# A change to a kernel

A Trainium2 kernel in Tile. Each change is traced through the code before it is run; then its result is given, and at the end why.

## The inputs

The reference program's inputs, by name, type and shape:

~~~text
x: float32 [2, 2048, 512]
ctx_768: float32 [2, 128, 384]
g_xattn: float32 [2]
g_ffn: float32 [2]
L0_xattn_Wq: float32 [512, 512]
L0_xattn_bq: float32 [512]
L0_xattn_Wkv: float32 [1024, 384]
L0_xattn_bkv: float32 [1024]
L0_xattn_Wo: float32 [512, 512]
L0_xattn_bo: float32 [512]
L0_ffn_w_router: float32 [512]
L0_ffn_W_qkv: float32 [1536, 512]
L0_ffn_W_out: float32 [512, 512]
L0_ffn_g1: float32 [512]
L0_ffn_g2: float32 [512]
L0_ffn_W1: float32 [1365, 512]
L0_ffn_W2: float32 [1365, 512]
L0_ffn_W3: float32 [512, 1365]
L1_xattn_Wq: float32 [512, 1024]
L1_xattn_Wk: float32 [384, 1024]
L1_xattn_Wv: float32 [384, 1024]
L1_xattn_Wo: float32 [1024, 512]
L1_xattn_bo: float32 [512]
L1_ffn_w1: float32 [2048, 512]
L1_ffn_conv_w: float32 [2048, 1, 3]
L1_ffn_conv_b: float32 [2048]
L1_ffn_w2: float32 [512, 2048]
~~~

## The kernel

This version passes the check below. Parts that the changes do not touch are left out, as marked.

~~~python
import math
from contextlib import ExitStack
import concourse.bass as bass
import concourse.tile as tile
from concourse import mybir
from concourse.bass import ds, ts
from concourse.masks import make_causal_mask, make_identity
from concourse._compat import with_exitstack
F32 = mybir.dt.float32
BF16 = mybir.dt.bfloat16
AF = mybir.ActivationFunctionType
ALU = mybir.AluOpType
AX = mybir.AxisListType
PSUM = bass.MemoryType.PSUM
P = 128
B, S, D = 2, 2048, 512
NT = B * S // P
TPB = S // P
BLK = 512
TB = BLK // P
NBLK = S // BLK
DC = D // P
M = 128
CC = 384 // P
H = 16
CAP = 256
DFF = 1365
NF = (DFF + P - 1) // P
HID = 2048
HC = HID // P
RND = 12582912.0
NEG = -1e30
def row_tiles(ap):
    return ap.rearrange("(c p) n -> p c n", p=P)
@with_exitstack
def flamingo_kernel(ctx: ExitStack, tc: tile.TileContext, a: dict, out: bass.AP):
    nc = tc.nc
    const = ctx.enter_context(tc.tile_pool(name="const", bufs=1))
    xres = ctx.enter_context(tc.tile_pool(name="xres", bufs=1))
    small = ctx.enter_context(tc.tile_pool(name="small", bufs=4))
    def psum_pool(stack, name, bufs):
        return stack.enter_context(tc.tile_pool(name=name, bufs=bufs, space=PSUM))
    ident = const.tile([P, P], F32, name="ident")
    make_identity(nc, ident)
    identb = const.tile([P, P], BF16, name="identb")
    nc.vector.tensor_copy(identb, ident)
    ones = const.tile([P, P], F32, name="ones")
    nc.gpsimd.memset(ones, 1.0)
    neghalf = const.tile([P, TB], F32, name="neghalf")
    nc.gpsimd.memset(neghalf, -0.5)
    graw = const.tile([P, 4], F32, name="graw")
    nc.sync.dma_start(out=graw[:, 0:2], in_=a["g_xattn"].partition_broadcast(P))
    nc.sync.dma_start(out=graw[:, 2:4], in_=a["g_ffn"].partition_broadcast(P))
    gate = const.tile([P, 4], F32, name="gate")
# ... lines 55 to 57 left out
    x = [xres.tile([P, D], F32, name=f"x{i}") for i in range(NT)]
    x_in = a["x"].rearrange("(n p) d -> n p d", p=P)
    def bcast_rows(psum, cols, mat):
        for j in range(cols.shape[1]):
            nc.tensor.transpose(
                psum[:, ts(j, P)], cols[:, j : j + 1].to_broadcast([P, P]), mat
            )
    def rsqrt(n, v, scale, eps, pool, name):
        t = pool.tile([P, n], F32, name=name + "_e", tag=f"rsq_e{n}")
        nc.vector.tensor_scalar(t, v, scale, eps, ALU.mult, ALU.add)
        r = pool.tile([P, n], F32, name=name, tag=f"rsq_r{n}")
        nc.gpsimd.tensor_tensor(r, t, neghalf[:, 0:n], ALU.pow)
        return r
    def ln_stats(tiles, name):
        n = len(tiles)
        st = small.tile([P, n, 6], F32, name=name + "_st", tag="ln_st")
        mv = small.tile([P, n, 2], F32, name=name + "_mv", tag="ln_mv")
        for i, t in enumerate(tiles):
            nc.vector.bn_stats(st[:, i, :], t)
            nc.vector.bn_aggr(mv[:, i, :], st[:, i, :])
        return mv, rsqrt(n, mv[:, :, 1], 1.0, 1e-5, small, name + "_rstd")
    def normalize(o, t, mv, rstd, i):
        nc.vector.tensor_scalar(
            o, t, mv[:, i, 0:1], rstd[:, i : i + 1], ALU.subtract, ALU.mult
        )
    def transpose_block(pool_ps, tag, tiles, evac):
        for d in range(DC):
            pt = pool_ps.tile([P, BLK], F32, name="ptr", tag=tag)
            for i, t in enumerate(tiles):
                nc.tensor.transpose(pt[:, ts(i, P)], t[:, ts(d, P)], ident)
            evac(d, pt)
    def softmax_rows(sc, n, width, pool, rowpool, out_tile):
        nmx = rowpool.tile([P, n], F32, name="nmx", tag=f"nmx{n}")
        nc.vector.tensor_reduce(nmx, sc, AX.X, ALU.max, negate=True)
        den = rowpool.tile([P, n], F32, name="den", tag=f"den{n}")
        for h in range(n):
            nc.scalar.activation(
                out_tile[:, h, :],
                sc[:, h, :],
                AF.Exp,
                bias=nmx[:, h : h + 1],
                accum_out=den[:, h : h + 1],
            )
        rden = rowpool.tile([P, n], F32, name="rden", tag=f"rden{n}")
        nc.vector.reciprocal(rden, den)
        nc.gpsimd.tensor_tensor(
            out_tile,
            out_tile,
            rden.unsqueeze(2).to_broadcast([P, n, width]),
            ALU.mult,
        )
    def cross_attention(L, nE, bias, g, load_x, after_block):
        E = nE * P
        dh = E // H
        hpc = P // dh
        cpg = 4 // hpc
        scale = 1.0 / math.sqrt(dh)
        with ExitStack() as st:
            w = st.enter_context(tc.tile_pool(name=L + "w", bufs=1))
            wq = w.tile([P, DC, E], F32, name=L + "wq")
            wo = w.tile([P, nE, D], F32, name=L + "wo")
            bo = w.tile([P, D], F32, name=L + "bo")
            kbd = w.tile([P, B, nE, hpc, M], F32, name=L + "kbd")
            nc.gpsimd.memset(kbd, 0.0)
            v = w.tile([P, B, E], F32, name=L + "v")
            if bias:
                bq = w.tile([P, nE], F32, name=L + "bq")
                bk = w.tile([P, nE], F32, name=L + "bk")
            with ExitStack() as st0:
                wkv = st0.enter_context(tc.tile_pool(name=L + "wkv", bufs=1))
                ps0 = psum_pool(st0, L + "ps0", 2)
                ctxT = wkv.tile([P, CC, B * M], F32, name=L + "ctxT")
                nc.sync.dma_start(out=ctxT, in_=row_tiles(a["ctxT"]))
                wk = wkv.tile([P, CC, E], F32, name=L + "wk")
                nc.sync.dma_start(out=wk, in_=row_tiles(a[L + "WkT"]))
                wv = wkv.tile([P, CC, E], F32, name=L + "wv")
                nc.sync.dma_start(out=wv, in_=row_tiles(a[L + "WvT"]))
                if bias:
                    nc.sync.dma_start(out=bq, in_=a[L + "bq"])
                    nc.sync.dma_start(out=bk, in_=a[L + "bk"])
                    bv = wkv.tile([P, E], F32, name=L + "bv")
                    nc.sync.dma_start(out=bv, in_=a[L + "bv"].partition_broadcast(P))
                load_x(0)
                nc.sync.dma_start(out=wq, in_=row_tiles(a[L + "WqT"]))
                nc.sync.dma_start(out=wo, in_=row_tiles(a[L + "WoT"]))
                nc.sync.dma_start(out=bo, in_=a[L + "bo"].partition_broadcast(P))
                for i in range(1, B * NBLK):
                    load_x(i)
                nc.vector.tensor_scalar(bo, bo, g, None, ALU.mult)
                for e in range(nE):
                    pk = ps0.tile([P, B * M], F32, name="pk", tag="pk")
                    for c in range(CC):
                        nc.tensor.matmul(
                            pk,
                            wk[:, c, ts(e, P)],
                            ctxT[:, c, :],
# ... lines 154 to 156 left out
                    for h in range(hpc):
                        r = slice(h * dh, (h + 1) * dh)
                        src = pk[r, :].rearrange("p (b m) -> p b m", b=B)
                        if bias:
                            nc.vector.tensor_scalar(
                                kbd[r, :, e, h, :], src, bk[r, e : e + 1], None, ALU.add
                            )
                        else:
                            nc.vector.tensor_copy(kbd[r, :, e, h, :], src)
                for b in range(B):
                    for n in range(E // 512):
                        pv = ps0.tile([P, 512], F32, name="pv", tag="pv")
                        for c in range(CC):
                            nc.tensor.matmul(
                                pv,
                                ctxT[:, c, ts(b, M)],
# ... lines 173 to 175 left out
                            )
                        if bias:
                            nc.vector.tensor_tensor(
                                v[:, b, ts(n, 512)], pv, bv[:, ts(n, 512)], ALU.add
                            )
                        else:
                            nc.scalar.copy(v[:, b, ts(n, 512)], pv)
            act = st.enter_context(tc.tile_pool(name=L + "act", bufs=2))
            row = st.enter_context(tc.tile_pool(name=L + "row", bufs=8))
            ps_mm = psum_pool(st, L + "ps_mm", 2)
            ps_sc = psum_pool(st, L + "ps_sc", 2)
            ps_tp = psum_pool(st, L + "ps_tp", 2)
            ps_o = psum_pool(st, L + "ps_o", 2)
            def front(b, blk):
                t0 = b * TPB + blk * TB
                tiles = [x[t0 + i] for i in range(TB)]
                mv, rstd = ln_stats(tiles, L + "ln")
                xn = []
                for i, t in enumerate(tiles):
                    o = act.tile([P, D], F32, name="xn", tag="xn", bufs=TB)
                    normalize(o, t, mv, rstd, i)
                    xn.append(o)
                    nc.gpsimd.tensor_tensor(t, t, bo, ALU.add)
                xnT = act.tile([P, DC, BLK], F32, name="xnT", tag="xnT")
                transpose_block(
                    ps_mm, "mm", xn, lambda d, pt: nc.scalar.copy(xnT[:, d, :], pt)
                )
                return xnT
            def queries(xnT, grp):
                qT = act.tile([P, cpg, BLK], F32, name="qT", tag="qT")
                for c in range(cpg):
                    e = grp * cpg + c
                    pq = ps_mm.tile([P, BLK], F32, name="pq", tag="mm")
                    for d in range(DC):
                        nc.tensor.matmul(
                            pq,
                            wq[:, d, ts(e, P)],
                            xnT[:, d, :],
                            start=(d == 0),
                            stop=(d == DC - 1),
                        )
                    if bias:
                        nc.vector.tensor_scalar(
                            qT[:, c, :], pq, bq[:, e : e + 1], scale, ALU.add, ALU.mult
                        )
                    else:
                        nc.vector.tensor_scalar(qT[:, c, :], pq, scale, None, ALU.mult)
                return qT
            def scores(b, qT, grp, t):
                sc = ps_sc.tile([P, 4, M], F32, name="sc", tag="sc")
                for c in range(cpg):
                    e = grp * cpg + c
                    nc.tensor.matmul(
                        sc[:, c * hpc : (c + 1) * hpc, :],
                        qT[:, c, ts(t, P)],
                        kbd[:, b, e, :, :],
                        start=True,
                        stop=True,
                    )
                A = act.tile([P, 4, M], F32, name="A", tag="A", bufs=4)
                softmax_rows(sc, 4, M, act, row, A)
                return A
            def transposed(A, AT, t):
                tp = ps_tp.tile([P, 4, P], F32, name="tp", tag="tp")
                for h in range(4):
                    nc.tensor.transpose(tp[:, h, :], A[:, h, :], ident)
                nc.vector.tensor_copy(AT[:, :, ts(t, P)], tp)
            def values(b, AT, OT, grp):
                for c in range(cpg):
                    po = ps_o.tile([P, BLK], F32, name="po", tag="o")
                    for h in range(hpc):
                        hd = grp * 4 + c * hpc + h
                        nc.tensor.matmul(
                            po[h * dh : (h + 1) * dh, :],
                            v[:, b, ts(hd, dh)],
                            AT[:, c * hpc + h, :],
                            start=True,
                            stop=True,
                        )
                    nc.scalar.copy(OT[:, grp * cpg + c, :], po)
            def back(b, blk, OT):
                for i in range(TB):
                    t = x[b * TPB + blk * TB + i]
                    pp = ps_mm.tile([P, D], F32, name="pp", tag="mm")
                    for e in range(nE):
                        nc.tensor.matmul(
                            pp,
                            OT[:, e, ts(i, P)],
                            wo[:, e, :],
                            start=(e == 0),
                            stop=(e == nE - 1),
                        )
                    nc.vector.scalar_tensor_tensor(t, pp, g, t, ALU.mult, ALU.add)
                return after_block(b, blk, act, ps_tp, ps_o)
            LAG = 2
            blocks = [(b, blk) for b in range(B) for blk in range(NBLK)]
            xnT = front(*blocks[0])
            qT = queries(xnT, 0)
            later = []
            for n, (b, blk) in enumerate(blocks):
                OT = act.tile([P, nE, BLK], F32, name="OT", tag="OT", bufs=1)
                As, AT, next_xnT, next_qT = {}, {}, None, None
                for u in range(4 * TB + LAG):
                    if u < 4 * TB:
                        grp, t = divmod(u, TB)
                        if t == 0 and grp > 0:
                            qT = next_qT
                        As[u] = scores(b, qT, grp, t)
                        if t == 0 and grp == 2 and n + 1 < len(blocks):
                            next_xnT = front(*blocks[n + 1])
                        if t == 1 and grp < 3:
                            next_qT = queries(xnT, grp + 1)
                        elif t == 1 and next_xnT is not None:
                            next_qT = queries(next_xnT, 0)
                    if u >= LAG:
                        grp, t = divmod(u - LAG, TB)
                        if t == 0:
                            AT[grp] = act.tile([P, 4, BLK], F32, name="AT", tag="AT")
                        transposed(As.pop(u - LAG), AT[grp], t)
                        if t == TB - 1:
                            values(b, AT.pop(grp), OT, grp)
                    if later:
                        later.pop(0)()
                for work in later:
                    work()
                later = back(b, blk, OT)
                xnT, qT = next_xnT, next_qT
            for work in later:
                work()
    sel_stack = ExitStack()
    selp = sel_stack.enter_context(tc.tile_pool(name="selp", bufs=1))
    rank = selp.tile([P, NT], F32, name="rank")
    score = selp.tile([P, NT], F32, name="score")
    keep_mul = selp.tile([P, NT], F32, name="keep_mul")
    keep_add = selp.tile([P, NT], F32, name="keep_add")
    xs = [selp.tile([P, D], F32, name=f"xs{i}") for i in range(4)]
    iota_p = selp.tile([P, 2], F32, name="iota_p")
    nc.gpsimd.iota(
        iota_p,
        pattern=[[P, 2]],
        base=0,
        channel_multiplier=1,
        allow_small_or_imprecise_dtypes=True,
    )
    with tc.tile_pool(name="router", bufs=1) as rp:
        w_router = rp.tile([P, D], F32, name="w_router")
        nc.sync.dma_start(out=w_router, in_=a["w_router"].partition_broadcast(P))
        iota_r = rp.tile([P, CAP], F32, name="iota_r")
        nc.gpsimd.iota(
            iota_r,
            pattern=[[1, CAP]],
            base=0,
            channel_multiplier=0,
            allow_small_or_imprecise_dtypes=True,
        )
        before = rp.tile([P, P], F32, name="before")
        nc.gpsimd.memset(before, 1.0)
        nc.gpsimd.affine_select(
            out=before,
            in_=before,
# ... lines 336 to 341 left out
        after = rp.tile([P, P], F32, name="after")
        nc.gpsimd.memset(after, 1.0)
        nc.gpsimd.affine_select(
            out=after,
            in_=after,
# ... lines 347 to 352 left out
        def load_x(i):
            for t in range(i * TB, (i + 1) * TB):
                nc.sync.dma_start(out=x[t], in_=x_in[t])
        def router(b, blk, act, ps_tp, ps_o):
            t0 = b * TPB + blk * TB
            mv, rstd = ln_stats([x[t0 + i] for i in range(TB)], "ln2")
            for i in range(TB):
                t = t0 + i
                xn = act.tile([P, D], F32, name="xn2", tag="xn2", bufs=2)
                normalize(xn, x[t], mv, rstd, i)
                nc.vector.scalar_tensor_tensor(
                    xn, xn, 1.0, w_router, ALU.mult, ALU.mult,
                    accum_out=score[:, t : t + 1],
                )
            tt = slice(t0, t0 + TB)
            nc.vector.tensor_scalar(keep_mul[:, tt], rstd, gf[0], None, ALU.mult)
            nc.vector.scalar_tensor_tensor(
                keep_add[:, tt], mv[:, :, 0], -1.0, keep_mul[:, tt], ALU.mult, ALU.mult
            )
            nc.vector.tensor_scalar(keep_mul[:, tt], keep_mul[:, tt], 1.0, None, ALU.add)
            return ranks(b, blk, ps_tp, ps_o)
        sb, cnt = {}, {}
        def ranks(b, blk, ps_tp, ps_o):
            done, end = blk * BLK, (blk + 1) * BLK
            def own(t):
                return score[:, b * TPB + t : b * TPB + t + 1]
            def count(t, lo, hi, op, k):
                junk = rp.tile([P, S], BF16, name="junk", tag="junk", bufs=2)
                nc.vector.tensor_scalar(
                    junk[:, lo:hi], sb[b][:, lo:hi], own(t), None, op, ALU.add,
                    accum_out=cnt[b][:, t, k : k + 1],
                )
            def spread():
                if blk == 0:
                    sb[b] = rp.tile([P, S], F32, name="sb", tag="sb")
                    cnt[b] = rp.tile([P, TPB, 7], F32, name="cnt", tag="cnt")
                    nc.gpsimd.memset(cnt[b], 0.0)
                pb = ps_tp.tile([P, BLK], F32, name="pb", tag="tp")
                bcast_rows(pb, score[:, ds(b * TPB + blk * TB, TB)], ident)
                nc.scalar.copy(sb[b][:, done:end], pb)
            def new(t):
                lo, hi = t * P, (t + 1) * P
                if lo > 0:
                    count(t, 0, lo, ALU.is_ge, 0)
                if hi < end:
                    count(t, hi, end, ALU.is_gt, 1)
                jd = rp.tile([P, 2, P], BF16, name="jd", tag="jd", bufs=2)
                for k, (op, m) in enumerate(((ALU.is_ge, before), (ALU.is_gt, after))):
                    nc.vector.scalar_tensor_tensor(
                        jd[:, k, :], sb[b][:, lo:hi], own(t), m, op, ALU.mult,
                        accum_out=cnt[b][:, t, 2 + k : 3 + k],
                    )
            def add_up():
                nc.vector.tensor_reduce(rank[:, ts(b, TPB)], cnt[b], AX.X, ALU.add)
                gather(b, ps_o)
            work = [spread]
            work += [
                lambda t=t: count(t, done, end, ALU.is_gt, 3 + blk - t // TB)
                for t in range(blk * TB)
            ]
            work += [lambda t=t: new(t) for t in range(blk * TB, (blk + 1) * TB)]
            return work + [add_up] if blk == NBLK - 1 else work
        def gather(b, ps_o):
            pg = [ps_o.tile([P, D], F32, name=f"pg{r}", tag="o") for r in range(2)]
            for t in range(TPB):
                oh = rp.tile([P, CAP], F32, name="oh", tag="oh", bufs=3)
                nc.vector.tensor_scalar(
                    oh, iota_r, rank[:, b * TPB + t : b * TPB + t + 1], None, ALU.is_equal
                )
                for r in range(2):
                    nc.tensor.matmul(
                        pg[r],
                        oh[:, ts(r, P)],
                        x[b * TPB + t],
                        start=(t == 0),
                        stop=(t == TPB - 1),
                    )
            for r in range(2):
                nc.scalar.copy(xs[b * 2 + r], pg[r])
        cross_attention("L0_", D // P, True, gx[0], load_x, router)
    with ExitStack() as st:
        AHEAD = 3
        wst = st.enter_context(tc.tile_pool(name="wst", bufs=AHEAD))
        keepp = st.enter_context(tc.tile_pool(name="keepp", bufs=1))
        w13 = {}
        def load_ffn(f):
            n = min(P, DFF - f * P)
            w1c = wst.tile([P, DC, P], F32, name="w1c", tag="w1c")
# ... lines 441 to 443 left out
            w2c = wst.tile([P, DC, P], F32, name="w2c", tag="w2c")
# ... lines 445 to 447 left out
            w3c = wst.tile([P, D], F32, name="w3c", tag="w3c")
            nc.sync.dma_start(out=w3c[:n, :], in_=a["W3T"][ds(f * P, n), :])
            w13[f] = (w1c, w2c, w3c)
        g1 = keepp.tile([P, DC], F32, name="g1")
        nc.sync.dma_start(out=g1, in_=a["g1"])
        g2 = keepp.tile([P, DC], F32, name="g2")
        nc.sync.dma_start(out=g2, in_=a["g2"])
        xa = [keepp.tile([P, D], F32, name=f"xa{i}") for i in range(4)]
        def wide(name):
            return keepp.tile([P, DC, BLK], F32, name=name, tag="wide", bufs=2)
        def rms_block(tiles, gcol, dst, pool, ps, tag, name):
            ss = pool.tile([P, 4], F32, name=name + "_ss", tag="rms_ss")
            hn = [pool.tile([P, D], F32, name="hn", tag="hn", bufs=4) for _ in tiles]
# ... lines 461 to 463 left out
            for i, t in enumerate(tiles):
                nc.vector.tensor_scalar(hn[i], t, r[:, i : i + 1], None, ALU.mult)
            transpose_block(
                ps,
                tag,
                hn,
                lambda d, pt: nc.vector.tensor_scalar(
                    dst[:, d, :], pt, gcol[:, d : d + 1], None, ALU.mult
                ),
            )
        with ExitStack() as sa:
            w = sa.enter_context(tc.tile_pool(name="w_attn", bufs=1))
            act = sa.enter_context(tc.tile_pool(name="act_attn", bufs=1))
            row = sa.enter_context(tc.tile_pool(name="row_attn", bufs=8))
            ps_mm = psum_pool(sa, "s2_mm", 2)
            ps_sc = psum_pool(sa, "s2_sc", 2)
            ps_tp = psum_pool(sa, "s2_tp", 2)
            ps_o = psum_pool(sa, "s2_o", 2)
            wqkv = w.tile([P, DC, 3 * D], F32, name="wqkv")
            for n in range(3):
# ... lines 484 to 486 left out
            wout = w.tile([P, DC, D], F32, name="wout")
# ... lines 488 to 490 left out
            mask = w.tile([P, 2 * P], F32, name="mask")
            nc.gpsimd.memset(mask[:, 0:P], 0.0)
            make_causal_mask(nc, mask[:, P:], NEG)
            mv, rstd = ln_stats(xs, "ln_sel")
            for i in range(4):
                normalize(xs[i], xs[i], mv, rstd, i)
            hT = wide("hT")
            rms_block(xs, g1, hT, act, ps_tp, "tp", "rms1")
            v2 = act.tile([P, 4, D], F32, name="v2")
            for i in range(4):
                pv = ps_mm.tile([P, D], F32, name="pv2", tag="mm")
                for d in range(DC):
                    nc.tensor.matmul(
                        pv,
                        hT[:, d, ts(i, P)],
                        wqkv[:, d, ds(2 * D, D)],
                        start=(d == 0),
                        stop=(d == DC - 1),
                    )
                nc.scalar.copy(v2[:, i, :], pv)
            OT = wide("OT2")
            for c in range(DC):
                kbs = act.tile([P, B, 4, CAP], F32, name="kb", tag="kb", bufs=2)
                nc.gpsimd.memset(kbs, 0.0)
                qc = act.tile([P, BLK], F32, name="qc", tag="qc", bufs=2)
                pq, pk = [ps_mm.tile([P, BLK], F32, name=n, tag="mm") for n in ("pq2", "pk2")]
                for pt, e in ((pq, c), (pk, DC + c)):
                    for d in range(DC):
                        nc.tensor.matmul(
                            pt,
                            wqkv[:, d, ts(e, P)],
                            hT[:, d, :],
                            start=(d == 0),
                            stop=(d == DC - 1),
                        )
                nc.vector.tensor_scalar(qc, pq, 1.0 / math.sqrt(D // H), None, ALU.mult)
                for h in range(4):
                    r = slice(32 * h, 32 * h + 32)
                    nc.scalar.copy(
                        kbs[r, :, h, :], pk[r, :].rearrange("p (b k) -> p b k", b=B)
                    )
                for b in range(B):
                    kb = kbs[:, b]
                    ps = ps_sc.tile([P, 4, P], F32, name="ps_q0", tag="sc")
                    nc.tensor.matmul(
                        ps,
                        qc[:, ds(b * CAP, P)],
                        kb[:, :, 0:P],
                        start=True,
                        stop=True,
                    )
                    A0 = act.tile([P, 4, P], F32, name="A0", tag="A0", bufs=2)
                    nc.vector.tensor_tensor(
                        A0,
                        ps,
                        mask[:, P:].unsqueeze(1).to_broadcast([P, 4, P]),
                        ALU.add,
                    )
                    softmax_rows(A0, 4, P, act, row, A0)
                    AT0 = act.tile([P, 4, P], F32, name="AT0", tag="AT0", bufs=2)
                    tp = ps_tp.tile([P, 4, P], F32, name="tp0", tag="tp")
                    for h in range(4):
                        nc.tensor.transpose(tp[:, h, :], A0[:, h, :], ident)
                    nc.vector.tensor_copy(AT0, tp)
                    AT1 = act.tile([P, 2, 4, P], F32, name="AT1", tag="AT1", bufs=2)
                    for j in range(2):
                        ps = ps_sc.tile([P, 2, CAP], F32, name="ps_q1", tag="sc")
                        nc.tensor.matmul(
                            ps,
                            qc[:, ds(b * CAP + P, P)],
                            kb[:, ts(j, 2), :],
                            start=True,
                            stop=True,
                        )
                        A1 = act.tile([P, 2, CAP], F32, name="A1", tag="A1", bufs=2)
                        nc.vector.tensor_tensor(
                            A1,
                            ps,
                            mask.unsqueeze(1).to_broadcast([P, 2, CAP]),
                            ALU.add,
                        )
                        softmax_rows(A1, 2, CAP, act, row, A1)
                        tp = ps_tp.tile([P, 2, 2, P], F32, name="tp1", tag="tp")
                        for kt in range(2):
                            for h in range(2):
                                nc.tensor.transpose(
                                    tp[:, kt, h, :], A1[:, h, ts(kt, P)], ident
                                )
                        nc.scalar.copy(AT1[:, :, ts(j, 2), :], tp)
                    po = ps_o.tile([P, CAP], F32, name="po2", tag="o")
                    for h in range(4):
                        r = slice(32 * h, 32 * h + 32)
                        hd = ts(c * 4 + h, 32)
                        nc.tensor.matmul(
                            po[r, 0:P], v2[:, 2 * b, hd], AT0[:, h, :], start=True, stop=True
                        )
                        for kt in range(2):
                            nc.tensor.matmul(
                                po[r, P:],
                                v2[:, 2 * b + kt, hd],
                                AT1[:, kt, h, :],
                                start=(kt == 0),
                                stop=(kt == 1),
                            )
                    nc.scalar.copy(OT[:, c, ts(b, CAP)], po)
            for i in range(4):
                pp = ps_mm.tile([P, D], F32, name="pp2", tag="mm")
                for c in range(DC):
                    nc.tensor.matmul(
                        pp,
                        OT[:, c, ts(i, P)],
                        wout[:, c, :],
                        start=(c == 0),
                        stop=(c == DC - 1),
                    )
                nc.scalar.copy(xa[i], pp)
                nc.vector.tensor_tensor(xs[i], pp, xs[i], ALU.add)
            h2T = wide("h2T")
            rms_block(xs, g2, h2T, act, ps_tp, "tp", "rms2")
        with ExitStack() as sf:
            act = sf.enter_context(tc.tile_pool(name="act_ffn", bufs=3))
            ps_u = psum_pool(sf, "s2_u", 2)
            ps_acc = psum_pool(sf, "s2_acc", 1)
            acc = [ps_acc.tile([P, D], F32, name=f"acc{i}") for i in range(4)]
            gT = {}
            def down(f):
                n = min(P, DFF - f * P)
                for i in range(4):
                    nc.tensor.matmul(
                        acc[i],
                        gT[f][:n, ts(i, P)],
                        w13[f][2][:n, :],
                        start=(f == 0),
                        stop=(f == NF - 1),
                    )
            for f in range(NF):
                n = min(P, DFF - f * P)
                pu = ps_u.tile([P, BLK], F32, name="pu", tag="u")
                pw = ps_u.tile([P, BLK], F32, name="pw", tag="w")
# ... lines 630 to 638 left out
                su = act.tile([P, BLK], F32, name="su", tag="su")
                nc.scalar.activation(su[:n, :], pu[:n, :], AF.Silu)
                gT[f] = act.tile([P, BLK], F32, name="gT", tag="gT")
# ... lines 642 to 649 left out
        with ExitStack() as ss:
            act = ss.enter_context(tc.tile_pool(name="act_sc", bufs=2))
            ps_b = psum_pool(ss, "s2_b", 2)
            ps_s = psum_pool(ss, "s2_s", 4)
            for n in range(B * NBLK):
                b = n // NBLK
                pb = ps_b.tile([P, BLK], F32, name="prank", tag="prank")
                bcast_rows(pb, rank[:, ts(n, TB)], ident)
                oh = act.tile([P, 2, BLK], F32, name="ohT", tag="ohT")
# ... lines 659 to 662 left out
                for i in range(TB):
# ... lines 664 to 671 left out
                    pd = ps_s.tile([P, D], F32, name="pd", tag="pd")
# ... lines 673 to 687 left out
    with ExitStack() as st:
        w = st.enter_context(tc.tile_pool(name="w4", bufs=1))
        w1q = w.tile([P, DC, HID], BF16, name="w1q")
        w2q = w.tile([P, HC, D], BF16, name="w2q")
        cw = w.tile([P, HC, 3], F32, name="cw")
        nc.sync.dma_start(out=cw, in_=a["conv_w"])
        cb = w.tile([P, HC], F32, name="cb")
        nc.sync.dma_start(out=cb, in_=a["conv_b"])
        step = w.tile([P, 2], F32, name="step")
        finstep = w.tile([P, 1], F32, name="finstep")
        with ExitStack() as sq:
            raw = sq.enter_context(tc.tile_pool(name="raw4", bufs=8))
            tmp = sq.enter_context(tc.tile_pool(name="tmp4", bufs=2))
# ... lines 701 to 707 left out
            ):
                wr, sums = [], small.tile([P, 4], F32, name="wsum", tag="wsum")
                for n in range(4):
                    t = raw.tile([P, HID], F32, name="wr", tag="wr")
# ... lines 712 to 714 left out
                    junk = tmp.tile([P, HID], F32, name="wq", tag="wq")
                    nc.scalar.activation(junk, t, AF.Abs, accum_out=sums[:, n : n + 1])
                    wr.append(t)
                tot = ps.tile([P, 4], F32, name="wtot", tag="wtot")
                nc.tensor.matmul(tot, ones, sums, start=True, stop=True)
                mean = small.tile([P, 1], F32, name="wmean", tag="wmean")
# ... lines 721 to 724 left out
                sw = small.tile([P, 1], F32, name="wscale", tag="wscale")
                nc.vector.reciprocal(sw, mean)
                nc.vector.reciprocal(step[:, k : k + 1], sw)
                for n in range(4):
                    q = tmp.tile([P, HID], F32, name="wq", tag="wq")
# ... lines 730 to 734 left out
        act = st.enter_context(tc.tile_pool(name="act4", bufs=2))
        row = st.enter_context(tc.tile_pool(name="row4", bufs=4))
        ps_h = psum_pool(st, "s4_h", 2)
        ps_tp = psum_pool(st, "s4_tp", 2)
        ps_o = psum_pool(st, "s4_o", 2)
        def quant_scale(mx, name):
            m = row.tile([P, TB], F32, name=name + "m", tag="qm")
            nc.vector.tensor_scalar(m, mx, 1e-5, None, ALU.max)
            s = row.tile([P, TB], F32, name=name + "s", tag="qs")
            nc.vector.reciprocal(s, m)
            nc.vector.tensor_scalar(s, s, 127.0, None, ALU.mult)
            inv = row.tile([P, TB], F32, name=name + "i", tag="qi")
            nc.vector.reciprocal(inv, s)
            return s, inv
        def quantize_rows(b, blk, xiT, inv_b):
# ... lines 750 to 752 left out
            mx = row.tile([P, TB], F32, name="mx4", tag="mx4")
            xn = []
            for i, t in enumerate(tiles):
                o = act.tile([P, D], F32, name="xn4", tag="xn4", bufs=TB)
# ... lines 757 to 764 left out
            for i, o in enumerate(xn):
                nc.vector.tensor_scalar(o, o, s[:, i : i + 1], RND, ALU.mult, ALU.add)
                q = act.tile([P, D], BF16, name="xi4", tag="xi4", bufs=TB)
# ... lines 768 to 770 left out
            for d in range(DC):
                pt = ps_tp.tile([P, BLK], BF16, name="pt4", tag="tp")
# ... lines 773 to 775 left out
            pb = ps_tp.tile([P, BLK], F32, name="pb4", tag="tp")
            bcast_rows(pb, inv, ident)
            nc.scalar.copy(inv_b[:, col], pb)
        for b in range(B):
            xiT = act.tile([P, DC, S + 2], BF16, name="xiT", tag="xiT", bufs=1)
            inv_b = act.tile([P, S + 2], F32, name="inv_b", tag="inv_b", bufs=1)
# ... lines 782 to 786 left out
            for blk in range(NBLK):
                t0 = blk * BLK
                amax = act.tile([P, BLK], F32, name="amax", tag="amax")
                hs = []
                for c in range(HC):
                    ph = ps_h.tile([P, 2 * BLK], F32, name="ph", tag="ph")
# ... lines 793 to 801 left out
                    u = act.tile([P, BLK + 2], F32, name="u", tag="u", bufs=3)
# ... lines 803 to 805 left out
                    h = act.tile([P, BLK], F32, name="h", tag="h", bufs=HC + 2)
# ... lines 807 to 820 left out
                    else:
                        ha = act.tile([P, BLK], F32, name="ha", tag="ha")
# ... lines 823 to 825 left out
                pm = ps_tp.tile([P, TB, P], F32, name="pm", tag="tp")
                for i in range(TB):
                    nc.tensor.transpose(pm[:, i, :], amax[:, ts(i, P)], ident)
                mx = row.tile([P, TB], F32, name="mxh", tag="mx4")
                nc.vector.tensor_reduce(mx, pm, AX.X, ALU.max)
                s, inv = quant_scale(mx, "hq")
                fin = row.tile([P, TB], F32, name="fin", tag="fin")
                nc.vector.tensor_scalar(fin, inv, finstep, None, ALU.mult)
                pb = ps_tp.tile([P, BLK], F32, name="ps4", tag="tp")
                bcast_rows(pb, s, ident)
                s_b = act.tile([P, BLK], F32, name="s_b", tag="s_b")
                nc.scalar.copy(s_b, pb)
                hq = []
                for c in range(HC):
                    nc.gpsimd.tensor_tensor(hs[c], hs[c], s_b, ALU.mult)
                    q = act.tile([P, BLK], BF16, name="hq", tag="hq", bufs=HC + 2)
                    nc.vector.tensor_scalar(q, hs[c], RND, RND, ALU.add, ALU.subtract)
                    hq.append(q)
                for i in range(TB):
                    t = b * TPB + blk * TB + i
                    po = ps_o.tile([P, D], F32, name="po4", tag="o")
# ... lines 847 to 860 left out
    def con(v):
        return np.ascontiguousarray(v)
    def col(v, n):
        return con(np.asarray(v).reshape(n, P).T)
# ... lines 865 to 897 left out
def kernel(**inputs):
# ... lines 899 to 902 left out
    for name, v in laid_out(inputs).items():
        arrays[f"in_{name}"] = v
        aps[name] = nc.dram_tensor(
            f"in_{name}", v.shape, mybir.dt.from_np(v.dtype), kind="ExternalInput"
        ).ap()
    out = nc.dram_tensor("out_x", (B * S, D), F32, kind="ExternalOutput").ap()
# ... lines 909 to 913 left out
~~~

## The check

Each version is built for the chip and then run in the instruction-level simulator with its race detector on. The run must end, and the outputs must be finite and agree with the reference within bounds. A version can fail by a data race, a semaphore race, a deadlock, NaN or inf, wrong values, a read of memory that it has not written, or a refusal by the build. The simulator fills memory that was never written with NaN and refuses most reads of bytes that still belong to an earlier tile. Tile gives a tile its slot at its first write; tiles of one tag take their slots in the order in which the code first writes them, while other ready work may be reordered; a deadlock over slots is found when the kernel is built.

## Change 1, to the kernel above

~~~diff
--- before.py
+++ after.py
@@ -110,15 +110,13 @@
         E = nE * P
         dh = E // H
         hpc = P // dh
-        cpg = 4 // hpc
         scale = 1.0 / math.sqrt(dh)
         with ExitStack() as st:
             w = st.enter_context(tc.tile_pool(name=L + "w", bufs=1))
             wq = w.tile([P, DC, E], F32, name=L + "wq")
             wo = w.tile([P, nE, D], F32, name=L + "wo")
             bo = w.tile([P, D], F32, name=L + "bo")
-            kbd = w.tile([P, B, nE, hpc, M], F32, name=L + "kbd")
-            nc.gpsimd.memset(kbd, 0.0)
+            kT = w.tile([P, B, nE, M], F32, name=L + "kT")
             v = w.tile([P, B, E], F32, name=L + "v")
             if bias:
                 bq = w.tile([P, nE], F32, name=L + "bq")
@@ -154,15 +152,13 @@
                             start=(c == 0),
                             stop=(c == CC - 1),
                         )
-                    for h in range(hpc):
-                        r = slice(h * dh, (h + 1) * dh)
-                        src = pk[r, :].rearrange("p (b m) -> p b m", b=B)
-                        if bias:
-                            nc.vector.tensor_scalar(
-                                kbd[r, :, e, h, :], src, bk[r, e : e + 1], None, ALU.add
-                            )
-                        else:
-                            nc.vector.tensor_copy(kbd[r, :, e, h, :], src)
+                    src = pk.rearrange("p (b m) -> p b m", b=B)
+                    if bias:
+                        nc.vector.tensor_scalar(
+                            kT[:, :, e, :], src, bk[:, e : e + 1], None, ALU.add
+                        )
+                    else:
+                        nc.vector.tensor_copy(kT[:, :, e, :], src)
                 for b in range(B):
                     for n in range(E // 512):
                         pv = ps0.tile([P, 512], F32, name="pv", tag="pv")
@@ -183,9 +179,9 @@
             act = st.enter_context(tc.tile_pool(name=L + "act", bufs=2))
             row = st.enter_context(tc.tile_pool(name=L + "row", bufs=8))
             ps_mm = psum_pool(st, L + "ps_mm", 2)
-            ps_sc = psum_pool(st, L + "ps_sc", 2)
-            ps_tp = psum_pool(st, L + "ps_tp", 2)
-            ps_o = psum_pool(st, L + "ps_o", 2)
+            ps_sc = psum_pool(st, L + "ps_sc", 4)
+            ps_tp = psum_pool(st, L + "ps_tp", 1)
+            ps_o = psum_pool(st, L + "ps_o", 1)
             def front(b, blk):
                 t0 = b * TPB + blk * TB
                 tiles = [x[t0 + i] for i in range(TB)]
@@ -201,58 +197,58 @@
                     ps_mm, "mm", xn, lambda d, pt: nc.scalar.copy(xnT[:, d, :], pt)
                 )
                 return xnT
-            def queries(xnT, grp):
-                qT = act.tile([P, cpg, BLK], F32, name="qT", tag="qT")
-                for c in range(cpg):
-                    e = grp * cpg + c
-                    pq = ps_mm.tile([P, BLK], F32, name="pq", tag="mm")
-                    for d in range(DC):
+            def queries(xnT, e):
+                qT = act.tile([P, BLK], F32, name="qT", tag="qT", bufs=3)
+                pq = ps_mm.tile([P, BLK], F32, name="pq", tag="mm")
+                for d in range(DC):
+                    nc.tensor.matmul(
+                        pq,
+                        wq[:, d, ts(e, P)],
+                        xnT[:, d, :],
+                        start=(d == 0),
+                        stop=(d == DC - 1),
+                    )
+                if bias:
+                    nc.vector.tensor_scalar(
+                        qT, pq, bq[:, e : e + 1], scale, ALU.add, ALU.mult
+                    )
+                else:
+                    nc.vector.tensor_scalar(qT, pq, scale, None, ALU.mult)
+                return qT
+            def scores(b, qT, e):
+                sc = [ps_sc.tile([P, TB, M], F32, name="sc", tag="sc") for _ in range(hpc)]
+                for t in range(TB):
+                    for h in range(hpc):
+                        r = slice(h * dh, (h + 1) * dh)
                         nc.tensor.matmul(
-                            pq,
-                            wq[:, d, ts(e, P)],
-                            xnT[:, d, :],
-                            start=(d == 0),
-                            stop=(d == DC - 1),
-                        )
-                    if bias:
-                        nc.vector.tensor_scalar(
-                            qT[:, c, :], pq, bq[:, e : e + 1], scale, ALU.add, ALU.mult
-                        )
-                    else:
-                        nc.vector.tensor_scalar(qT[:, c, :], pq, scale, None, ALU.mult)
-                return qT
-            def scores(b, qT, grp, t):
-                sc = ps_sc.tile([P, 4, M], F32, name="sc", tag="sc")
-                for c in range(cpg):
-                    e = grp * cpg + c
+                            sc[h][:, t, :],
+                            qT[r, ts(t, P)],
+                            kT[r, b, e, :],
+                            start=True,
+                            stop=True,
+                        )
+                return sc
+            def probabilities(sc):
+                A = act.tile([P, TB, M], F32, name="A", tag="A", bufs=4)
+                softmax_rows(sc, TB, M, act, row, A)
+                return A
+            def transposed(A, AT):
+                tp = ps_tp.tile([P, TB, P], F32, name="tp", tag="tp")
+                for t in range(TB):
+                    nc.tensor.transpose(tp[:, t, :], A[:, t, :], ident)
+                nc.vector.tensor_copy(AT, tp.rearrange("p t n -> p (t n)"))
+            def values(b, AT, OT, e):
+                po = ps_o.tile([P, BLK], F32, name="po", tag="o")
+                for h in range(hpc):
+                    hd = e * hpc + h
                     nc.tensor.matmul(
-                        sc[:, c * hpc : (c + 1) * hpc, :],
-                        qT[:, c, ts(t, P)],
-                        kbd[:, b, e, :, :],
+                        po[h * dh : (h + 1) * dh, :],
+                        v[:, b, ts(hd, dh)],
+                        AT[h],
                         start=True,
                         stop=True,
                     )
-                A = act.tile([P, 4, M], F32, name="A", tag="A", bufs=4)
-                softmax_rows(sc, 4, M, act, row, A)
-                return A
-            def transposed(A, AT, t):
-                tp = ps_tp.tile([P, 4, P], F32, name="tp", tag="tp")
-                for h in range(4):
-                    nc.tensor.transpose(tp[:, h, :], A[:, h, :], ident)
-                nc.vector.tensor_copy(AT[:, :, ts(t, P)], tp)
-            def values(b, AT, OT, grp):
-                for c in range(cpg):
-                    po = ps_o.tile([P, BLK], F32, name="po", tag="o")
-                    for h in range(hpc):
-                        hd = grp * 4 + c * hpc + h
-                        nc.tensor.matmul(
-                            po[h * dh : (h + 1) * dh, :],
-                            v[:, b, ts(hd, dh)],
-                            AT[:, c * hpc + h, :],
-                            start=True,
-                            stop=True,
-                        )
-                    nc.scalar.copy(OT[:, grp * cpg + c, :], po)
+                nc.scalar.copy(OT[:, e, :], po)
             def back(b, blk, OT):
                 for i in range(TB):
                     t = x[b * TPB + blk * TB + i]
@@ -266,7 +262,7 @@
                             stop=(e == nE - 1),
                         )
                     nc.vector.scalar_tensor_tensor(t, pp, g, t, ALU.mult, ALU.add)
-                return after_block(b, blk, act, ps_tp, ps_o)
+                return after_block(b, blk, act, ps_tp, ps_mm)
             LAG = 2
             blocks = [(b, blk) for b in range(B) for blk in range(NBLK)]
             xnT = front(*blocks[0])
@@ -275,25 +271,27 @@
             for n, (b, blk) in enumerate(blocks):
                 OT = act.tile([P, nE, BLK], F32, name="OT", tag="OT", bufs=1)
                 As, AT, next_xnT, next_qT = {}, {}, None, None
-                for u in range(4 * TB + LAG):
-                    if u < 4 * TB:
-                        grp, t = divmod(u, TB)
-                        if t == 0 and grp > 0:
-                            qT = next_qT
-                        As[u] = scores(b, qT, grp, t)
-                        if t == 0 and grp == 2 and n + 1 < len(blocks):
-                            next_xnT = front(*blocks[n + 1])
-                        if t == 1 and grp < 3:
-                            next_qT = queries(xnT, grp + 1)
-                        elif t == 1 and next_xnT is not None:
-                            next_qT = queries(next_xnT, 0)
+                for u in range(H + LAG):
+                    if u < H:
+                        e, h = divmod(u, hpc)
+                        if h == 0:
+                            if e > 0:
+                                qT = next_qT
+                            sc = scores(b, qT, e)
+                            if e == nE // 2 and n + 1 < len(blocks):
+                                next_xnT = front(*blocks[n + 1])
+                        As[u] = probabilities(sc[h])
+                        if h == 1:
+                            if e < nE - 1:
+                                next_qT = queries(xnT, e + 1)
+                            elif next_xnT is not None:
+                                next_qT = queries(next_xnT, 0)
                     if u >= LAG:
-                        grp, t = divmod(u - LAG, TB)
-                        if t == 0:
-                            AT[grp] = act.tile([P, 4, BLK], F32, name="AT", tag="AT")
-                        transposed(As.pop(u - LAG), AT[grp], t)
-                        if t == TB - 1:
-                            values(b, AT.pop(grp), OT, grp)
+                        e, h = divmod(u - LAG, hpc)
+                        AT[h] = act.tile([P, BLK], F32, name="AT", tag="AT", bufs=2 * hpc)
+                        transposed(As.pop(u - LAG), AT[h])
+                        if h == hpc - 1:
+                            values(b, [AT.pop(i) for i in range(hpc)], OT, e)
                     if later:
                         later.pop(0)()
                 for work in later:
~~~

### Trace

1. The diff, in order.
 - Header: `cpg` goes. `kbd` `[P, B, nE, hpc, M]` and its memset give way to `kT` `[P, B, nE, M]`.
 - Keys: the per-head copy becomes one write of `kT[:, :, e, :]` from `pk`.
 - PSUM pools: `ps_sc` 2 to 4, `ps_tp` 2 to 1, `ps_o` 2 to 1, `ps_mm` stays 2.
 - `queries`: `qT` is now `[P, BLK]`, tag `qT`, bufs 3.
 - `scores`: `hpc` tiles of tag `sc`, with `dh`-row operands. `probabilities` is split off.
 - `transposed` and `values`: one `AT` of `[P, BLK]` per head, and `po` under tag `o`.
 - `back`: `after_block(b, blk, act, ps_tp, ps_mm)` in place of `ps_o`.
 - Main loop: `u` counts heads, and `AT` has bufs `2 * hpc`.

2. Constants. The printed call is `cross_attention("L0_", D // P, True, gx[0], load_x, router)`. So nE = 4, E = 512, dh = 512/16 = 32, hpc = 128/32 = 4. `H + LAG` = 18 trips, and e runs 0 to 3. The old `cpg` was 1 and has no remaining use in the new text.

3. Does `kT` hold every byte that is read? `pk` is `[P, 256]`, and its view `p (b m) -> p b m` is `[128, 2, 128]`. The destination `kT[:, :, e, :]` is `[128, 2, 128]`. For e = 0..3 all of `kT` is written. The bias is `bk[:, e : e + 1]`, one value per partition, and partition 32h+j of chunk e is head 4e+h, as before. VectorE reads PSUM and writes SBUF, which is legal. The zero fill was needed only because the full-K matmul mixed heads. With K limited to 32 rows no zero block is read, so dropping the memset leaves no unwritten read.

4. Are the new matmuls legal and correct? For h = 3, `r` = 96..127: lhsT is `qT[96:128, ts(t, P)]`, `[32, 128]`, and rhs is `kT[96:128, b, e, :]`, `[32, 128]`. Both start at partition 96. The output `sc[3][:, t, :]` is `[128, 128]` fp32, 512 bytes inside a 2048-byte bank. The Trainium skill's TensorE page allows row tiles at 0/32/64/96. The sum over 32 rows is head 4e+3's dot product, which the zero-padded `kbd` also gave.

5. Do different row tiles meet in one bank? The PSUM page of the Trainium skill says that TensorE writes from different row tiles into one bank × quadrant collide. Here row tile h writes only `sc[h]`. Each `sc` tile is 4·128·4 = 2048 bytes, one bank. The four are first written at t = 0 in order h = 0..3, so they hold four different slots. Within `sc[h]` the writes for t = 0..3 come from the same row tile. For e = 1 slot h gets `sc[h]` again, after its readers release it. No collision is found.

6. Do the `sc` slots deadlock? At u = 0, `scores` takes all four. `probabilities(sc[0])` to `probabilities(sc[3])` follow at u = 0, 1, 2, 3. At u = 4 the next four are written, with every reader of the earlier ones already in the code. No cycle comes from this tag.

7. `qT`: `queries(xnT, 1)` runs at u = 1 and `scores` uses it at u = 4. At u = 13 (e = 3, h = 1) `queries(next_xnT, 0)` runs, and `next_xnT` was made at u = 8 (`e == nE // 2`). At most two are live against three slots. On the last block `next_xnT` is None and the branch is skipped.

8. `A`, `AT` and `OT`. `A` of head u is read at u + 2, so at most three are live in four slots. `transposed(As.pop(0), AT[0])` is at u = 2: `tp[:, t, :]` is media by query for tile t, and `tp` flattened is `[128, 512]`, matching `AT`. `values` comes at u = 5, 9, 13 and 17, with four `AT` tiles read and eight slots. `po[h * dh : (h + 1) * dh, :]` takes K = 128 from `v[:, b, ts(4e + h, 32)]`, so every row group is used and only the column tile moves. At u = 17, `OT[:, 3, :]` is written, before `back` reads it.

9. Softmax: `softmax_rows(sc, TB, M, act, row, A)` has n = 4 and width 128. `sc[h][:, t, :]` is one query row over 128 media, so maximum and sum are per query and head. `nmx`, `den` and `rden` have tags of n = 4, and every column is written.

10. `ps_tp` with one slot: `transposed` writes `tp` and then copies it. `spread` writes `pb` under the same tag `tp` and copies it at once. No tile of the tag stays open over another, so one slot delays but does not block.

11. What does the new argument of `after_block` do? The callee is `router(b, blk, act, ps_tp, ps_o)`, which returns `ranks(b, blk, ps_tp, ps_o)`, whose `add_up` calls `gather(b, ps_o)`. The parameter now is the pool `ps_mm`. `gather` is not in the diff and still reads `ps_o.tile([P, D], F32, name=f"pg{r}", tag="o") for r in range(2)`. So pool `L0_ps_mm` receives tiles under two tags: `mm` (`ptr`, `pq`, `pp`) and `o` (`pg0`, `pg1`).

12. Do two tags of one pool share its two slots? Slots are shared among tiles of the same tag, so each tag has its own `bufs` slots. The later feed-forward section agrees: `ps_u` with bufs 2 and tags `u` and `w` takes four banks, and `ps_acc` with four names at bufs 1 takes four, exactly eight. Thus `ps_mm` now needs 2 for `mm` and 2 for `o`, four banks.

13. The bank total, with all four pools open in `st`:
 - `ps_mm`: 2 + 2 = 4.
 - `ps_sc`: 4 slots of 2048 bytes = 4.
 - `ps_tp`: 1.
 - `ps_o`: 1, for `po`.
 That is 10 banks, or 20 KiB per partition. The Trainium skill's PSUM page gives 8 banks, 16 KiB. `ps0` lies in `st0`, closed before, so nothing else counts. Before the change the sum was 2 + 2 + 2 + 2 = 8, because `pg` and `po` shared tag `o` in `ps_o`. The header counts 2 + 4 + 1 + 1 = 8 look complete, but they leave out the moved `pg` pair.

14. Is `gather` reached in the build? At blk = 3, `work + [add_up]` is returned for b = 0 and for b = 1. The loops are Python loops, so the call is traced during the build. The pop loop or `for work in later` always runs it.

15. Weighing. The row-tiled scores, the removed zero fill, the loop indices and the slot lifetimes close. The PSUM demand of ten banks against eight depends on no schedule and is met before any instruction is simulated. The forecast is that the build finds no space for the PSUM pools of the cross-attention section.

Verdict before the run: the build refuses it (chance of passing: 4 in 100).

### Result

The version was refused by the build.

~~~text
ValueError: Not enough space for pool "L0_ps_tp" with 2 kb per partition, max_allocated=0 in MemoryType.PSUM. There was 0 banks left
  Pool allocated at kernel.py:42
  line 908, in kernel: flamingo_kernel(tc, aps, out)
~~~

## Trying a fix

Steps 11 to 13 found this. `L0_ps_mm` with four banks and `L0_ps_sc` with four fill all eight, so "0 banks left" meets the one-slot `L0_ps_tp`, whose tile is the "2 kb". The `pg` pair must share tag `mm`.

~~~diff
--- before.py
+++ after.py
@@ -412,5 +412,5 @@
             return work + [add_up] if blk == NBLK - 1 else work
         def gather(b, ps_o):
-            pg = [ps_o.tile([P, D], F32, name=f"pg{r}", tag="o") for r in range(2)]
+            pg = [ps_o.tile([P, D], F32, name=f"pg{r}", tag="mm") for r in range(2)]
             for t in range(TPB):
                 oh = rp.tile([P, CAP], F32, name="oh", tag="oh", bufs=3)
~~~

With one tag, `ps_mm` needs two banks and the pools total 2 + 4 + 1 + 1 = 8. The new risk is that `pg0` and `pg1` hold both `mm` slots together. Inside `gather` no other `mm` tile is written, and both are copied out before `back` writes `pp`, so no cycle appears. Operand shapes and SBUF totals look sound; the row-tiled scores, not yet simulated, remain the main doubt. Chance of passing: 88 in 100.

The patched version passed the check.

The run confirms that the PSUM pools fit and that the row-tiled scores and pool counts pass together; the patched version was not run on a chip. The patch cures the shortage and keeps the whole change. It gives up overlap: `pg0` and `pg1` hold both `mm` slots, so the next `ptr`, `pq` or `pp` waits. The cause's "must share tag `mm`" is too strong: `ps_sc` with tag `sc` also counts eight banks, untested.

## Why change 1 failed

The rule that decides is that within one pool, without `offset=`, slots are shared only within a tag. It comes from the Tile API, and the code agrees with it where `ps_u` (two tags, bufs 2) and `ps_acc` (four names) fill eight banks. Before the change `pg` and `po` shared tag `o` of `ps_o`, so the move to another pool brought a tag that this pool did not have.

On a chip. The build refuses this version, so no program exists and nothing reaches a chip.

The trace in hindsight. Steps 11 to 13 decided it, and they hold: the unchanged `tag="o"` in `gather`, two slots for each tag, and the sum of ten banks. The patched version differs from the refused one in the tag alone, so its run also shows that the row-tiled scores, the removed memset, the single `tp` slot and the new loop indices of steps 3 to 10 pass the check together.

To carry over. When a pool argument is redirected to another pool, follow it to the callee that allocates from it and read the tag there. A tag new to that pool adds its own `bufs` slots, each as many whole banks as its largest tile needs (one bank here), so recount all eight PSUM banks by pool and tag rather than from the `bufs` numbers in the pool headers.
